# A change to a kernel

A Trainium2 kernel in Tile for eight cores. Each change is traced through the code before it is run; then its result is given, and at the end why.

## The inputs

From the reference program:

~~~python
kernel_name = 'mk_prb_d2_jaxref_r8_03e24e'
~~~

The reference program's inputs, by name, type and shape, before any split over the cores:

~~~text
L0_attn_x: bfloat16 [8, 256, 128]
L0_attn_Wq: bfloat16 [128, 128]
L0_attn_bq: bfloat16 [128]
L0_attn_Wk: bfloat16 [128, 128]
L0_attn_bk: bfloat16 [128]
L0_attn_Wv: bfloat16 [128, 128]
L0_attn_bv: bfloat16 [128]
L0_attn_Wo: bfloat16 [128, 128]
L0_attn_bo: bfloat16 [128]
L0_ffn_gate_w: bfloat16 [8, 128]
L0_ffn_experts_gate_up: bfloat16 [8, 352, 128]
L0_ffn_experts_down: bfloat16 [8, 128, 176]
L0_ffn_shared_gate_w: bfloat16 [352, 128]
L0_ffn_shared_up_w: bfloat16 [352, 128]
L0_ffn_shared_down_w: bfloat16 [128, 352]
L0_ffn_shared_expert_gate_w: bfloat16 [1, 128]
L1_attn_Wq: bfloat16 [128, 1024]
L1_attn_bq: bfloat16 [1024]
L1_attn_Wkv: bfloat16 [128, 256]
L1_attn_bkv: bfloat16 [256]
L1_attn_Wo: bfloat16 [1024, 128]
L1_ffn_wg_red: bfloat16 [16, 128]
L1_ffn_wg: bfloat16 [8, 16]
L1_ffn_w1: bfloat16 [8, 128, 512]
L1_ffn_b1: bfloat16 [8, 512]
L1_ffn_w2: bfloat16 [8, 512, 128]
L1_ffn_b2: bfloat16 [8, 128]
~~~

## The kernel

This version passes the check below.

~~~python
import math
from contextlib import ExitStack
import numpy as np
import concourse.bass as bass
from concourse import mybir
import ml_dtypes
AF = mybir.ActivationFunctionType
ALU = mybir.AluOpType
BF = mybir.dt.bfloat16
HF = mybir.dt.float16
F32 = mybir.dt.float32
I32 = mybir.dt.int32
AX = mybir.AxisListType
EN = mybir.EngineType
NEG = -1.0e30
CAP = 64
NDYN = 3
NS = (8 + NDYN) * CAP
def input_shard_spec():
    return {"L0_attn_x": (("core_a", "core_b", "hbm"), None, None)}
class _Table:
    def __init__(self):
        self.parts, self.at, self.n = [], {}, 0
    def add(self, name, a, kind="f16"):
        a = np.asarray(a, np.float32)
        full = np.zeros((128, a.shape[1]), np.float32)
        full[: a.shape[0]] = a
        if kind == "f16":
            bits = full.astype(np.float16).view(np.uint16)
        elif kind == "bf16":
            bits = full.astype(ml_dtypes.bfloat16).view(np.uint16)
        else:
            bits = full.view(np.uint16)
        self.at[name] = (self.n, bits.shape[1], kind)
        self.parts.append(bits)
        self.n += bits.shape[1]
        if self.n % 2:
            self.parts.append(np.zeros((128, 1), np.uint16))
            self.n += 1
    def array(self):
        return np.ascontiguousarray(np.concatenate(self.parts, 1)).view(np.float16)
    def views(self, tile):
        dts = {"f16": HF, "bf16": BF, "f32": F32}
        out = {}
        for k, (o, n, kind) in self.at.items():
            ap = tile[:, o:o + n]
            out[k] = ap if kind == "f16" else ap.bitcast(dts[kind])
        return out
def _tables():
    p = np.arange(128)
    ta = _Table()
    eye = np.eye(128, dtype=np.float32)
    ta.add("ident", eye)
    ta.add("nident", -eye)
    h = np.arange(16)
    i, j = h % 4, h // 4
    ta.add("hm", (p[:, None] // 8 == h), "f32")
    ta.add("aug", (p[:, None] == 32 * j + 8 * ((i + 1) % 4)), "f32")
    tb = _Table()
    q, k = p[:, None], p[None, :]
    tb.add("mask_qk", np.where(k <= q, 0.0, NEG), "bf16")
    tb.add("mask_kq", np.where(q <= k, 0.0, NEG), "bf16")
    tb.add("ones", np.ones((128, 128)))
    tb.add("triu", (q < k))
    pos = np.arange(256, dtype=np.float32)[:, None]
    inv = np.exp(-math.log(10000.0) * np.arange(0, 128, 2, dtype=np.float32) / 128).astype(np.float32)
    ang = pos * inv[None, :]
    pe = np.zeros((256, 128), np.float32)
    pe[:, 0::2] = np.sin(ang)
    pe[:, 1::2] = np.cos(ang)
    tb.add("peT", np.ascontiguousarray(pe.T))
    e = np.arange(8)
    tb.add("lte", (e[:, None] < e[None, :]))
    tb.add("lti", (e[:, None] <= e[None, :]))
    tb.add("lt64", 64.0 * (e[:, None] < e[None, :]))
    tb.add("eidx", e[:, None])
    tb.add("iota64", np.broadcast_to(64.0 * np.arange(1, 4), (128, 3)))
    tb.add("offs", np.concatenate([0.0 * e, 64.0 * e, 512.0 - 64.0 - 64.0 * e])[None, :])
    tb.add("rev", np.broadcast_to(8.0 - e, (128, 8)))
    tb.add("iotab", np.broadcast_to(np.array([0, 1, 2, 99]), (128, 4)))
    tb.add("slot", p[:, None] + 128.0 * np.arange(6)[None, :], "f32")
    tb.add("iota", np.broadcast_to(np.arange(NS), (128, NS)))
    return ta, tb
def kernel(tc, ins, outs):
    nc = tc.nc
    out = outs[0]
    V, S_, G, T = nc.vector, nc.scalar, nc.gpsimd, nc.tensor
    ta, tb = _tables()
    ta_d = nc.inline_tensor(ta.array(), name="ta")
    tb_d = nc.inline_tensor(tb.array(), name="tb")
    with (
        nc.allow_non_contiguous_dma(reason="small weights"),
        nc.allow_low_precision(reason="16-bit operands"),
        tc.sbuf_pool(name="w", bufs=1) as wp,
        tc.sbuf_pool(name="work", bufs=2) as kp,
        tc.psum_pool(name="ps_s", bufs=2) as ps_s,
        tc.psum_pool(name="ps_st", bufs=2) as ps_st,
        tc.psum_pool(name="ps_o", bufs=1) as ps_o,
        tc.psum_pool(name="ps_m", bufs=3) as ps_m,
        ExitStack() as stack,
    ):
        stack.enter_context(tc.manual_schedule(engines={EN.PE, EN.Activation, EN.DVE, EN.SP, EN.Pool}))
        cnt = [0]
        def sb(shape, dt=BF, name=None, pool=wp, **kw):
            cnt[0] += 1
            return pool.tile(list(shape), dt, name=name or f"t{cnt[0]}", **kw)
        def pm(shape, dt=F32, pool=ps_m, tag="m"):
            cnt[0] += 1
            return pool.tile(list(shape), dt, name=f"pm{cnt[0]}", tag=tag)
        def mm(o, l, r, start=False):
            T.matmul(o, l, r, start=start, stop=True, skip_group_check=True)
        def col(ap):
            return ap.rearrange("(o c) -> o c", o=1)
        x_in = sb([128, 2, 128], name="x_in")
        tat = sb([128, ta.n], HF, name="tat")
        w0 = sb([128, 4, 128], name="w0")
        rg = sb([9, 128], name="rg")
        rb = sb([2, 128], name="rb")
        rc_ = sb([11, 128], name="rc_")
        bo = sb([1, 128], name="bo")
        guT = sb([128, 2816], name="guT")
        sgu = sb([128, 2, 3, 128], name="sgu")
        sdn = sb([128, 352], name="sdn")
        nc.sync.dma_start(out=x_in[:], in_=ins["L0_attn_x"][0].rearrange("(p t) c -> p t c", t=2))
        nc.scalar.dma_start(out=tat[:], in_=ta_d[:])
        nc.sync.dma_start(out=w0[:, 1, :], in_=ins["L0_attn_Wk"][:, :])
        nc.scalar.dma_start(out=w0[:, 0, :], in_=ins["L0_attn_Wq"][:, :])
        nc.gpsimd.dma_start(out=rb[0:1, :], in_=col(ins["L0_attn_bq"]))
        nc.gpsimd.dma_start(out=rb[1:2, :], in_=col(ins["L0_attn_bk"]))
        nc.gpsimd.dma_start(out=rg[8:9, :], in_=ins["L0_ffn_shared_expert_gate_w"][:, :])
        nc.sync.dma_start(out=rg[0:8, :], in_=ins["L0_ffn_gate_w"][:, :])
        S_.preload_act_table_set("silu_and_others")
        nc.sync.dma_start_transpose(out=guT[:], in_=ins["L0_ffn_experts_gate_up"].rearrange("e i h -> (e i) h"))
        nc.sync.dma_start(out=w0[:, 2, :], in_=ins["L0_attn_Wv"][:, :])
        for w, nm in enumerate(("shared_gate_w", "shared_up_w")):
            src = ins["L0_ffn_" + nm][:, :]
            nc.sync.dma_start(out=sgu[:, w], in_=bass.AP(tensor=src.tensor, offset=src.offset,
                                                         ap=[[128, 128], [112 * 128, 3], [1, 128]]))
        nc.sync.dma_start(out=sdn[:], in_=ins["L0_ffn_shared_down_w"][:, :])
        nc.sync.dma_start(out=w0[:, 3, :], in_=ins["L0_attn_Wo"][:, :])
        nc.sync.dma_start(out=rc_[0:2, :], in_=ins["L1_attn_bkv"].rearrange("(h d) -> h d", d=128))
        nc.sync.dma_start(out=rc_[2:3, :], in_=col(ins["L0_attn_bv"]))
        nc.sync.dma_start(out=rc_[3:11, :], in_=ins["L1_attn_bq"].rearrange("(h d) -> h d", d=128))
        dnr = ins["L0_ffn_experts_down"].rearrange("e h i -> (e h) i")
        dA = sb([128, 8, 128], name="dA")
        dB = sb([128, 7, 128], name="dB")
        dC = sb([128, 8, 128], name="dC")
        nc.sync.dma_start_transpose(out=dA[:].rearrange("p e h -> p (e h)"), in_=dnr[:, 0:128])
        A = ta.views(tat)
        ident, nident = A["ident"], A["nident"]
        eps = sb([128, 1], F32, name="eps")
        V.memset(eps[:], 1e-5)
        junk = sb([128, 256], HF, name="junk")
        V.memset(junk[:].bitcast(F32), 0.0)
        mhalf = sb([128, 2], F32, name="mhalf")
        V.memset(mhalf[:], -0.5)
        onesb = sb([1, 128], HF, name="onesb")
        V.memset(onesb[:], 1.0)
        mx = sb([128, 4, 2, 128], HF, name="mx")
        V.memset(mx[:].bitcast(F32), 0.0)
        v0 = sb([128, 2, 16, 9], HF, name="v0")
        V.memset(v0[:, :, :, 8:9], 1.0)
        obank = ps_o.tile([128, 512], F32, name="obank", tag="o")
        fill = [True]
        def warm(n, bank=None):
            for _ in range(n):
                if bank is None:
                    mm(obank[:, 384:512], junk[:, 0:128], junk[:, 128:256], start=fill[0])
                    fill[0] = False
                else:
                    mm(bank[:], junk[:, 0:128], junk[:, 128:256], start=True)
        warm(32)
        def stats(src, tag):
            st = sb([128, 2, 6], F32, name=f"st{tag}")
            mv = sb([128, 2, 2], F32, name=f"mv{tag}")
            for t in range(2):
                V.bn_stats(st[:, t, :], src[:, t, :])
            for t in range(2):
                V.bn_aggr(mv[:, t, :], st[:, t, :])
            return mv
        def normalise(src, mv, rs, tag, dst):
            xn = sb([128, 2, 128], HF, name=f"xn{tag}")
            for t in range(2):
                V.tensor_scalar(xn[:, t, :], src[:, t, :], mv[:, t, 0:1], rs[:, t:t + 1], ALU.subtract, ALU.mult)
            pt = pm([128, 2, 128], HF)
            for t in range(2):
                T.transpose(pt[:, t, :], xn[:, t, :], ident)
            V.tensor_copy(dst, pt[:])
            return xn
        mv0 = stats(x_in, "0")
        rs0 = sb([128, 2], F32, name="rs0")
        ve0 = sb([128, 2], F32, name="ve0")
        V.tensor_scalar(ve0[:], mv0[:, :, 1], 1e-5, None, ALU.add)
        G.tensor_tensor(rs0[:], ve0[:], mhalf[:], ALU.pow)
        identb = sb([128, 128], name="identb")
        V.tensor_copy(identb[:], ident)
        xnT = sb([128, 256], HF, name="xnT")
        xn = normalise(x_in, mv0, rs0, "0", xnT[:].rearrange("c (t p) -> c t p", t=2))
        pgw = pm([128, 9])
        mm(pgw[:], rg[:], ident[0:9, 0:9], start=True)
        gwT = sb([128, 9], name="gwT")
        S_.copy(gwT[:], pgw[:])
        pb0 = pm([128, 2])
        mm(pb0[:], rb[:], ident[0:2, 0:2], start=True)
        b0 = sb([128, 2], F32, name="b0")
        S_.copy(b0[:], pb0[:])
        warm(4)
        hh = sb([128, 4, 12, CAP], HF, name="hh")
        pq = pm([128, 256])
        mm(pq[:], w0[:, 0, :], xnT[:], start=True)
        pk = pm([128, 256])
        mm(pk[:], w0[:, 1, :], xnT[:], start=True)
        qT0 = sb([128, 256], HF, name="qT0")
        kT0 = sb([128, 256], HF, name="kT0")
        kx = sb([128, 16, 256], HF, name="kx")
        V.tensor_scalar(qT0[:], pq[:], b0[:, 0:1], None, ALU.add)
        S_.activation(kT0[:], pk[:], AF.Identity, bias=b0[:, 1:2])
        pl = pm([128, 2, 9])
        for t in range(2):
            mm(pl[:, t, :], xnT[:, t * 128:(t + 1) * 128], gwT[:], start=(t == 0))
        warm(18)
        lg = sb([128, 2, 9], F32, name="lg")
        S_.copy(lg[:], pl[:])
        def mask_k(eng, i, j):
            h = 4 * j + i
            eng.tensor_scalar(kx[:, h, :], kT0[:], A["hm"][:, h:h + 1], A["aug"][:, h:h + 1], ALU.mult, ALU.add)
        heads = [(i, j) for i in range(4) for j in range(4)]
        for n in range(2):
            mask_k(V, *heads[n])
        for n in range(2, 16):
            mask_k(G, *heads[n])
        sc0 = 1.0 / math.sqrt(8.0)
        po = obank[:, 0:288].rearrange("p (t h d) -> p t h d", t=2, h=16)
        on = sb([128, 2, 16, 8], HF, name="on")
        qm = sb([128, 4, 256], HF, name="qm")
        def l0_s(i, j):
            pss = ps_s.tile([128, 2, 256], F32, name=f"s{i}{j}", tag="s")
            for qt in range(2):
                mm(pss[:, qt, :], qT0[:, qt * 128:(qt + 1) * 128], kx[:, 4 * j + i, :], start=(qt == 0))
            return pss
        def l0_m(i, j, pss):
            V.reduce_max(mx[:, i, :, 32 * j + 8 * ((i + 1) % 4)], pss[:], axis=AX.X)
        def l0_neg(i):
            pn = pm([128, 256])
            mm(pn[:], ident, qT0[:], start=True)
            for qt in range(2):
                mm(pn[:, qt * 128:(qt + 1) * 128], mx[:, i, qt, :], nident)
            S_.copy(qm[:, i, :], pn[:])
        pTs = {}
        def l0_exp(i, j):
            pst = ps_st.tile([128, 2, 256], F32, name=f"st{i}{j}", tag="st")
            for kt in range(2):
                mm(pst[:, kt, :], kx[:, 4 * j + i, kt * 128:(kt + 1) * 128], qm[:, i, :], start=(kt == 0))
            pT = sb([128, 2, 256], name=f"pT{i}{j}", pool=kp, tag="pT", bufs=3)
            S_.activation(pT[:], pst[:], AF.Exp, scale=sc0)
            pTs[i, j] = pT
        def l0_pv(i, j):
            h = 4 * j + i
            pT = pTs.pop((i, j))
            for qt in range(2):
                for kt in range(2):
                    mm(po[:, qt, h, :], pT[:, kt, qt * 128:(qt + 1) * 128], v0[:, kt, h, :],
                       start=((i, j) == heads[0] and qt == 0 and kt == 0))
        def l0_norm(i):
            rec = sb([128, 2, 4], F32, name=f"rec{i}")
            V.reciprocal(rec[:], po[:, :, i::4, 8])
            V.tensor_tensor(on[:, :, i::4, :], po[:, :, i::4, 0:8], rec[:].unsqueeze(3).to_broadcast([128, 2, 4, 8]), ALU.mult)
        suT = sb([128, 2, 3, 128], name="suT")
        dS = sb([128, 3, 128], name="dS")
        def shared_T(dst, src):
            p = pm([128, 3, 128], BF)
            for j in range(3):
                T.transpose(p[:, j, :], src(j), identb[:])
            S_.copy(dst, p[:])
        hT = sb([128, 15, 256], HF, name="hT")
        sg = sb([128, 15, 256], HF, name="sg")
        xw = sb([128, 9, 256], HF, name="xw")
        def up(o, which, c, src):
            if c < 8:
                e = c
                mm(o[:, :], guT[:, e * 352 + 176 * which:e * 352 + 176 * which + 128], src(e), start=True)
            elif c < 12:
                for s in range(2):
                    e = 2 * (c - 8) + s
                    f = e * 352 + 176 * which + 112
                    mm(o[64 * s:64 * s + 64, :], guT[:, f:f + 64], src(e), start=True)
            else:
                mm(o[:, :], suT[:, which, c - 12, :], src(8), start=True)
        PAIRS = [(0, 2), (2, 2), (4, 2), (6, 2), (8, 2), (10, 2), (12, 2), (14, 1)]
        def ffn_g(p):
            c, n = PAIRS[p]
            pg = pm([128, n, 256], pool=ps_st, tag="st")
            for s in range(n):
                up(pg[:, s, :], 0, c + s, lambda e: xnT[:])
            S_.activation(sg[:, c:c + n, :], pg[:], AF.Silu)
        def ffn_u(p):
            c, n = PAIRS[p]
            pu = pm([128, n, 256])
            for s in range(n):
                up(pu[:, s, :], 1, c + s, lambda e: xw[:, e, :])
            V.tensor_tensor(hT[:, c:c + n, :], sg[:, c:c + n, :], pu[:], ALU.mult)
        def down(pa, p):
            c0, n = PAIRS[p]
            for c in range(c0, c0 + n):
                for t in range(2):
                    ts = slice(t * 128, (t + 1) * 128)
                    if c < 8:
                        l, r = hT[0:112, c, ts], dA[0:112, c, :]
                    elif c < 12:
                        l, r = hT[:, c, ts], dB[:, 2 * (c - 8), :]
                    else:
                        k = 112 if c < 14 else 128
                        l, r = hT[0:k, c, ts], dS[0:k, c - 12, :]
                    mm(pa[:, t, :], l, r)
        top = sb([128, 2, 8], F32, name="top")
        for t in range(2):
            V.max(top[:, t, :], lg[:, t, 0:8])
        ex = sb([128, 2, 9], F32, name="ex")
        V.tensor_copy(ex[:, :, 8:9], lg[:, :, 8:9])
        V.tensor_tensor(ex[:, :, 0:8], lg[:, :, 0:8], top[:, :, 0:1].to_broadcast([128, 2, 8]), ALU.subtract)
        th = sb([128, 2, 9], F32, name="th")
        S_.activation(th[:], ex[:], AF.Tanh, scale=0.5)
        msk = sb([128, 2, 8], F32, name="msk")
        V.tensor_tensor(msk[:], lg[:, :, 0:8], top[:, :, 1:2].to_broadcast([128, 2, 8]), ALU.is_ge)
        s00 = l0_s(0, 0)
        l0_m(0, 0, s00)
        num = sb([128, 2, 9], F32, name="num")
        V.tensor_scalar(num[:], th[:], 1.0, None, ALU.add)
        den = sb([128, 2, 8], F32, name="den")
        V.tensor_scalar(den[:], th[:, :, 0:8], -1.0, 1.0, ALU.mult, ALU.add)
        V.reciprocal(den[:], den[:])
        s01 = l0_s(0, 1)
        ffn_g(0)
        ffn_g(1)
        l0_m(0, 1, s01)
        ee = sb([128, 2, 8], F32, name="ee")
        V.tensor_tensor(ee[:], num[:, :, 0:8], den[:], ALU.mult)
        wt = sb([128, 2, 9], HF, name="wt")
        V.tensor_scalar(wt[:, :, 8:9], num[:, :, 8:9], 0.5, None, ALU.mult)
        ssum = sb([128, 2], F32, name="ssum")
        V.reduce_sum(ssum[:], ee[:], axis=AX.X)
        V.tensor_tensor(ee[:], ee[:], msk[:], ALU.mult)
        V.reciprocal(ssum[:], ssum[:])
        s02 = l0_s(0, 2)
        ffn_g(2)
        V.tensor_tensor(wt[:, :, 0:8], ee[:], ssum[:].unsqueeze(2).to_broadcast([128, 2, 8]), ALU.mult)
        l0_m(0, 2, s02)
        s03 = l0_s(0, 3)
        ffn_g(3)
        shared_T(suT[:, 0], lambda j: sgu[:, 0, j, :])
        pwt = pm([9, 2, 128], HF)
        for t in range(2):
            T.transpose(pwt[:, t, :], wt[:, t, :], ident)
        wT = sb([9, 256], HF, name="wT")
        S_.copy(wT[:], pwt[:].rearrange("e t n -> e (t n)"))
        wd = tc.dram_tile([9, 256], HF, name="wd")
        wb = sb([128, 9, 256], HF, name="wb")
        nc.sync.dma_start(out=wd[:, :], in_=wT[:])
        nc.sync.dma_start(out=wb[:], in_=wd[:, :].partition_broadcast(128))
        nc.sync.dma_start_transpose(out=dB[:].rearrange("p e h -> p (e h)"), in_=bass.AP(
            tensor=dnr.tensor, offset=dnr.offset + 112, ap=[[176, 896], [1, 128]]))
        nc.sync.dma_start_transpose(out=dC[:].rearrange("p e h -> p (e h)"), in_=dnr[:, 48:176])
        b1s = sb([128, 512], name="b1s")
        b2f = sb([128, 128], name="b2f")
        G.memset(b1s[:], 0.0)
        G.memset(b2f[:], 0.0)
        for e in range(9):
            G.tensor_tensor(xw[:, e, :], xnT[:], wb[:, e, :], ALU.mult)
        l0_m(0, 3, s03)
        s10 = l0_s(1, 0)
        ffn_g(4)
        l0_m(1, 0, s10)
        pv = pm([128, 2, 128])
        for t in range(2):
            mm(pv[:, t, :], xnT[:, t * 128:(t + 1) * 128], w0[:, 2, :], start=(t == 0))
        S_.copy(v0[:, :, :, 0:8], pv[:].rearrange("p t (h d) -> p t h d", d=8))
        s11 = l0_s(1, 1)
        l0_neg(0)
        l0_m(1, 1, s11)
        ffn_g(5)
        s12 = l0_s(1, 2)
        ffn_g(6)
        l0_m(1, 2, s12)
        ffn_g(7)
        s13 = l0_s(1, 3)
        l0_m(1, 3, s13)
        S_.preload_act_table_set("natural_log_exp_and_others")
        shared_T(suT[:, 1], lambda j: sgu[:, 1, j, :])
        nc.sync.dma_start(out=bo[:], in_=col(ins["L0_attn_bo"]))
        wgr = sb([16, 128], name="wgr")
        nc.sync.dma_start(out=wgr[:], in_=ins["L1_ffn_wg_red"][:, :])
        wg = sb([8, 16], name="wg")
        nc.sync.dma_start(out=wg[:], in_=ins["L1_ffn_wg"][:, :])
        tbt = sb([128, tb.n], HF, name="tbt")
        nc.sync.dma_start(out=tbt[:], in_=tb_d[:])
        B = tb.views(tbt)
        wkv1 = sb([128, 256], name="wkv1")
        nc.sync.dma_start(out=wkv1[:], in_=ins["L1_attn_Wkv"][:, :])
        wq1 = sb([128, 1024], name="wq1")
        nc.sync.dma_start(out=wq1[:], in_=ins["L1_attn_Wq"][:, :])
        wo1 = sb([128, 8, 128], name="wo1")
        nc.sync.dma_start(out=wo1[:], in_=ins["L1_attn_Wo"].rearrange("(h d) e -> d h e", d=128))
        nc.sync.dma_start(out=b1s[0:8, :], in_=ins["L1_ffn_b1"][:, :])
        nc.sync.dma_start(out=b2f[0:8, :], in_=ins["L1_ffn_b2"][:, :])
        w1 = sb([128, 8, 512], name="w1")
        nc.sync.dma_start(out=w1[:], in_=ins["L1_ffn_w1"].rearrange("e c f -> c e f"))
        w2 = sb([128, 8, 4, 128], name="w2")
        nc.sync.dma_start(out=w2[:], in_=ins["L1_ffn_w2"].rearrange("e (p k) c -> p e k c", k=4))
        prc = pm([128, 11])
        mm(prc[:], rc_[:], ident[0:11, 0:11], start=True)
        bc = sb([128, 11], F32, name="bc")
        S_.copy(bc[:], prc[:])
        bk1 = sb([128, 1], F32, name="bk1")
        S_.mul(bk1[:], bc[:, 0:1], 1.0 / math.sqrt(128.0))
        bkv1, bv0, bq1 = bc[:, 0:2], bc[:, 2:3], bc[:, 3:11]
        G.tensor_copy(dB[64:128, 0:7:2, :], dC[64:128, 1:8:2, :])
        P1 = sb([128, 8, 512], HF, name="P1")
        peq = sb([128, 8, 256], HF, name="peq")
        for h in range(8):
            G.tensor_scalar(peq[:, h, :], B["peT"], bq1[:, h:h + 1], None, ALU.add)
        G.memset(P1[:, :, 0:128], 0.0)
        vw = sb([128, 2, 8, 128], HF, name="vw")
        E64 = sb([128, 12, CAP], HF, name="E64")
        G.memset(E64[:], 0.0)
        G.tensor_copy(E64[0:8, 0:8, :], ident[0:8, 0:8].unsqueeze(2).to_broadcast([8, 8, CAP]))
        pa = None
        l0_m(*heads[8], l0_s(*heads[8]))
        for n, (i, j) in enumerate(heads):
            if n < 7:
                l0_m(*heads[9 + n], l0_s(*heads[9 + n]))
            l0_exp(i, j)
            if n < 8:
                if n == 2:
                    shared_T(dS[:], lambda j: sdn[:, 112 * j:112 * j + 128])
            if n in (1, 5, 9):
                l0_neg(1 + n // 4)
            if n == 7:
                pa = pm([128, 2, 128], pool=ps_s, tag="s")
                mm(pa[:, 0, :], onesb[:], bo[:], start=True)
                mm(pa[:, 1, :], onesb[:], bo[:])
            if 7 <= n < 15:
                ffn_u(n - 7)
            if n >= 9:
                down(pa, n - 9)
            if n > 1:
                l0_pv(*heads[n - 2])
            if n in (6, 10, 14):
                l0_norm(n // 4 - 1)
            if n == 6:
                wgf = sb([8, 16], F32, name="wgf")
                ss = sb([8, 1], F32, name="ss")
                V.tensor_tensor(wgf[:], wg[:], wg[:], ALU.mult)
                V.reduce_sum(ss[:], wgf[:], axis=AX.X)
                V.tensor_scalar(ss[:], ss[:], 1e-8, None, ALU.max)
            if n == 8:
                S_.activation(ss[:], ss[:], AF.Ln)
                S_.activation(ss[:], ss[:], AF.Exp, scale=-0.5)
                wgu = sb([8, 16], HF, name="wgu")
                V.tensor_scalar(wgu[:], wg[:], ss[:], None, ALU.mult)
            if n == 10:
                pgu = pm([16, 8])
                mm(pgu[:], wgu[:], ident[0:8, 0:8], start=True)
                wguT = sb([16, 8], HF, name="wguT")
                V.tensor_copy(wguT[:], pgu[:])
            if n == 12:
                pgm = pm([128, 8])
                mm(pgm[:], wgr[:], wguT[:], start=True)
                gm = sb([128, 8], HF, name="gm")
                V.tensor_copy(gm[:], pgm[:])
        l0_pv(*heads[14])
        down(pa, 7)
        l0_pv(*heads[15])
        l0_norm(3)
        fb = pm([128, 128])
        warm(8, fb)
        pot = pm([128, 2, 128], HF)
        oT = [sb([128, 128], HF, name=f"oT{t}") for t in range(2)]
        for t in range(2):
            T.transpose(pot[:, t, :], on[:, t].rearrange("p h d -> p (h d)"), ident)
        S_.activation(oT[0][:], pot[:, 0, :], AF.Identity, bias=bv0)
        V.tensor_scalar(oT[1][:], pot[:, 1, :], bv0, None, ALU.add)
        warm(3, fb)
        x1 = sb([128, 2, 128], F32, name="x1")
        st1 = sb([128, 2, 6], F32, name="st1")
        mv1 = sb([128, 2, 2], F32, name="mv1")
        for t in range(2):
            mm(pa[:, t, :], oT[t][:], w0[:, 3, :])
        for t in range(2):
            V.tensor_tensor(x1[:, t, :], pa[:, t, :], x_in[:, t, :], ALU.add)
        for t in range(2):
            V.bn_stats(st1[:, t, :], x1[:, t, :])
        for t in range(2):
            V.bn_aggr(mv1[:, t, :], st1[:, t, :])
        warm(25, fb)
        rs1 = sb([128, 2], F32, name="rs1")
        ve1 = sb([128, 2], F32, name="ve1")
        S_.activation(ve1[:], mv1[:, :, 1], AF.Ln, bias=eps[:])
        S_.activation(rs1[:], ve1[:], AF.Exp, scale=-0.5)
        ynT = sb([128, 256], HF, name="ynT")
        yn = sb([128, 2, 128], HF, name="yn")
        for t in range(2):
            V.tensor_scalar(yn[:, t, :], x1[:, t, :], mv1[:, t, 0:1], rs1[:, t:t + 1], ALU.subtract, ALU.mult)
        pyn = pm([128, 2, 128], HF)
        for t in range(2):
            T.transpose(pyn[:, t, :], yn[:, t, :], ident)
        warm(4, fb)
        S_.copy(ynT[:].rearrange("c (p t) -> c t p", t=2), pyn[:])
        qT = sb([128, 8, 256], HF, name="qT")
        k1 = sb([128, 256], HF, name="k1")
        v1 = sb([128, 256], HF, name="v1")
        sc1 = 1.0 / math.sqrt(128.0)
        def q_pair(h, on_act):
            pq1 = pm([128, 2, 256])
            for s in range(2):
                mm(pq1[:, s, :], wq1[:, (h + s) * 128:(h + s + 1) * 128], ynT[:], start=(s == 0))
            if on_act:
                mm(pq1[:], ident, peq[:, h:h + 2, :])
                S_.copy(qT[:, h:h + 2, :], pq1[:])
            else:
                V.tensor_tensor(qT[:, h:h + 2, :], peq[:, h:h + 2, :], pq1[:], ALU.add)
        GR = [(1, 0, 2), (1, 2, 2), (0, 0, 4), (1, 4, 2), (1, 6, 2), (0, 4, 4)]
        nm = sb([128, 16], F32, name="nm")
        rsum = sb([128, 16], F32, name="rsum")
        Pq = sb([128, 6, 512], HF, name="Pq")
        ss_ = {}
        def gcol(g):
            return sum(n for _, _, n in GR[:g])
        def scores(g):
            qt, h0, n = GR[g]
            w = 512 // n
            pool, tag = ((ps_s, "s"), (ps_st, "st"))[g % 2]
            pss = pm([128, n, w], pool=pool, tag=tag)
            for s in range(n):
                mm(pss[:, s, :], qT[:, h0 + s, qt * 128:qt * 128 + 128], k1[:, 0:w], start=(s == 0))
            mm(pss[:, :, w - 128:w], ident, B["mask_qk"].unsqueeze(1).to_broadcast([128, n, 128]))
            ss_[g] = pss
        def rowmax(g):
            c, n = gcol(g), GR[g][2]
            V.reduce_max(nm[:, c:c + n], ss_[g][:], axis=AX.X, negate=True)
        def expo(g):
            c, n = gcol(g), GR[g][2]
            w = 512 // n
            for s in range(n):
                S_.activation(Pq[:, g, s * w:(s + 1) * w], ss_[g][:, s, :], AF.Exp, bias=nm[:, c + s:c + s + 1],
                              accum_out=rsum[:, c + s:c + s + 1])
        def recip(g):
            c, n = gcol(g), GR[g][2]
            V.reciprocal(rsum[:, c:c + n], rsum[:, c:c + n])
        def scale(g, eng):
            c, n = gcol(g), GR[g][2]
            w = 512 // n
            if eng is V:
                recip(g)
            for s in range(n):
                p = Pq[:, g, s * w:(s + 1) * w]
                eng.tensor_scalar(p, p, rsum[:, c + s:c + s + 1], None, ALU.mult)
        pts = {}
        def turn(g):
            n = GR[g][2]
            w = 512 // n
            pt = pm([128, n, w], HF)
            for s in range(n):
                for kt in range(w // 128):
                    o = w - 128 * (kt + 1)
                    lo = s * w + kt * 128
                    T.transpose(pt[:, s, o:o + 128], Pq[:, g, lo:lo + 128], ident)
            pts[g] = pt
        def turned(g, on_act):
            qt, h0, n = GR[g]
            src = pts[g][:]
            if qt == 0:
                dst = P1[:, h0:h0 + 4, 256:384]
            else:
                base = P1[:, h0:h0 + 2, 128:256]
                dst = bass.AP(tensor=base.tensor, offset=base.offset, ap=[base.ap[0], [512, 2], [256, 2], [1, 128]])
                src = src.rearrange("p s (b q) -> p s b q", b=2)
            (S_.copy if on_act else V.tensor_copy)(dst, src)
        def l1_vw(kt, hf, on_act):
            pvw = pm([128, 512])
            mm(pvw[:], v1[:, kt * 128:(kt + 1) * 128], wo1[:, hf * 4:hf * 4 + 4, :].rearrange("d h e -> d (h e)"),
               start=True)
            (S_.copy if on_act else V.tensor_copy)(vw[:, kt, hf * 4:hf * 4 + 4, :], pvw[:].rearrange("p (h e) -> p h e", e=128))
        acc = obank[:, 0:256].rearrange("p (t c) -> p t c", t=2)
        first = [True]
        def l1_pv(h):
            for t in range(2):
                mm(acc[:, t, :], P1[:, h, 256 + t:512:2], vw[:, 0, h, :], start=first[0])
                first[0] = False
                mm(acc[:, t, :], P1[:, h, t:256:2], vw[:, 1, h, :])
        xg = sb([128, NS], HF, name="xg")
        def gather(lo, hi):
            pxg = pm([128, hi - lo])
            for t in range(2):
                mm(pxg[:], yn[:, t, :], D[:, t, lo:hi], start=(t == 0))
            V.tensor_copy(xg[:, lo:hi], pxg[:])
        pk1 = pm([128, 256])
        mm(pk1[:], wkv1[:, 0:128], ynT[:], start=True)
        mm(pk1[:], ident, B["peT"])
        S_.activation(k1[:], pk1[:], AF.Identity, bias=bk1[:], scale=sc1)
        q_pair(0, True)
        q_pair(2, False)
        pv1 = pm([128, 256])
        mm(pv1[:], wkv1[:, 128:256], ynT[:], start=True)
        S_.activation(v1[:], pv1[:], AF.Identity, bias=bkv1[:, 1:2])
        pl1 = pm([128, 2, 8], pool=ps_s, tag="s")
        for t in range(2):
            mm(pl1[:, t, :], ynT[:, t::2], gm[:], start=(t == 0))
        m1 = sb([128, 2], F32, name="m1")
        V.reduce_max(m1[:], pl1[:], axis=AX.X)
        l1 = sb([128, 2, 8], F32, name="l1")
        scores(0)
        V.tensor_tensor(l1[:], pl1[:], m1[:].unsqueeze(2).to_broadcast([128, 2, 8]), ALU.subtract)
        rowmax(0)
        l1_vw(0, 0, True)
        scores(1)
        rev = B["rev"].unsqueeze(1).to_broadcast([128, 2, 8])
        ohr = sb([128, 2, 8], HF, name="ohr")
        V.scalar_tensor_tensor(ohr[:], l1[:], 0.0, rev, ALU.is_ge, ALU.mult)
        rowmax(1)
        om = sb([128, 2], HF, name="om")
        V.reduce_max(om[:], ohr[:], axis=AX.X)
        expo(0)
        scores(2)
        q_pair(4, True)
        rowmax(2)
        oh = sb([128, 2, 8], HF, name="oh")
        V.tensor_tensor(oh[:], om[:].unsqueeze(2).to_broadcast([128, 2, 8]), rev, ALU.is_equal)
        q_pair(6, False)
        expo(1)
        pcn = pm([8, 1])
        for t in range(2):
            mm(pcn[:], oh[:, t, :], B["ones"][:, 0:1], start=(t == 0))
        scores(3)
        rowmax(3)
        expo(2)
        l1_vw(1, 0, True)
        cmp = sb([8, 3], HF, name="cmp")
        V.tensor_tensor(cmp[:], B["iota64"][0:8, :], pcn[:].to_broadcast([8, 3]), ALU.is_lt)
        scores(4)
        scale(0, V)
        rowmax(4)
        expo(3)
        nb = sb([8, 1], HF, name="nb")
        V.reduce_sum(nb[:], cmp[:], axis=AX.X)
        scores(5)
        warm(8)
        turn(0)
        prk = pm([128, 2, 3, 8])
        for t in range(2):
            mm(prk[:, t], onesb[:], B["offs"][0:1, :], start=(t == 0))
            mm(prk[:, t, 0, :], B["triu"], oh[:, t, :])
        mm(prk[:, 1, 0, :], B["ones"], oh[:, 0, :])
        for t in range(2):
            mm(prk[:, t, 2, :], nb[:].to_broadcast([8, 128]), B["lt64"][0:8, :])
        pbs = pm([8, 2])
        mm(pbs[:, 0:1], B["lte"][0:8, :], nb[:], start=True)
        mm(pbs[:, 1:2], B["lti"][0:8, :], nb[:])
        scale(1, V)
        px = sb([128, 2, 3, 8], F32, name="px")
        V.tensor_tensor(px[:], prk[:], oh[:].unsqueeze(2).to_broadcast([128, 2, 3, 8]), ALU.mult)
        rowmax(5)
        expo(4)
        expo(5)
        pr = sb([128, 2, 3], F32, name="pr")
        V.reduce_sum(pr[:], px[:], axis=AX.X)
        recip(2)
        scale(2, G)
        bs = sb([8, 2], F32, name="bs")
        V.tensor_copy(bs[:], pbs[:])
        ps = sb([128, 2], F32, name="ps")
        V.scalar_tensor_tensor(ps[:], pr[:, :, 0], 64.0, pr[:, :, 2], ALU.is_ge, ALU.mult)
        V.tensor_tensor(pr[:, :, 1], pr[:, :, 0], pr[:, :, 1], ALU.add)
        Eg = sb([8, 4], HF, name="Eg")
        V.tensor_scalar(Eg[:], B["iotab"][0:8, :], bs[:, 0:1], None, ALU.is_ge)
        V.tensor_tensor(ps[:], ps[:], pr[:, :, 1], ALU.add)
        E = sb([8, 4], HF, name="E")
        V.scalar_tensor_tensor(E[:], B["iotab"][0:8, :], bs[:, 1:2], Eg[:], ALU.is_lt, ALU.mult)
        turn(1)
        psh = sb([128, 2], HF, name="psh")
        V.tensor_copy(psh[:], ps[:])
        D = sb([128, 2, NS], HF, name="D")
        for t in range(2):
            V.tensor_scalar(D[:, t, :], B["iota"], ps[:, t:t + 1], None, ALU.is_equal)
        warm(14)
        ppb = pm([128, 2, 128], pool=ps_s, tag="s")
        for t in range(2):
            mm(ppb[:, t, :], psh[:, t:t + 1].to_broadcast([128, 128]), ident, start=(t == 0))
        pei = pm([1, 4])
        mm(pei[:], B["eidx"][0:8, :], E[:], start=True)
        turned(0, False)
        ei = sb([1, 4], I32, name="ei")
        V.tensor_copy(ei[:], pei[:])
        V.tensor_copy(E64[0:8, 8:12, :], E[:].unsqueeze(2).to_broadcast([8, 4, CAP]))
        turned(1, False)
        gather(0, 512)
        warm(6)
        turn(2)
        turned(2, False)
        e1 = sb([128, 2, 8], F32, name="e1")
        S_.activation(e1[:], l1[:], AF.Exp)
        S_.preload_act_table_set("gelu_and_others")
        pbc = sb([128, 256], HF, name="pbc")
        S_.copy(pbc[:], ppb[:].rearrange("p t n -> p (t n)"))
        scale(3, V)
        scale(4, V)
        scale(5, V)
        w1d = sb([128, NDYN, 512], name="w1d")
        w2d = sb([128, NDYN, 4, 128], name="w2d")
        for b in range(NDYN):
            e = nc.sync.value_load(ei[0:1, b:b + 1], min_val=0, max_val=7)
            nc.sync.dma_start(out=w1d[:, b, :], in_=ins["L1_ffn_w1"][bass.ds(e, 1)].rearrange("o c f -> c (o f)"))
            nc.sync.dma_start(out=w2d[:, b], in_=ins["L1_ffn_w2"][bass.ds(e, 1)].rearrange("o (p k) c -> p (o k) c", k=4))
        def w1k(b, k):
            return w1[:, b, k::4] if b < 8 else w1d[:, b - 8, k::4]
        def w2k(b, k):
            return w2[:, b, k, :] if b < 8 else w2d[:, b - 8, k, :]
        E64f = E64[:].rearrange("e b s -> e (b s)")
        y = sb([128, 6, 128], HF, name="y")
        DT = sb([128, 6, 256], HF, name="DT")
        def ffn1_up(b0_, n, m, k, pool, tag):
            ph = pm([128, n * CAP], pool=pool, tag=tag)
            mm(ph[:], b1s[:, k::4], E64f[:, b0_ * CAP:(b0_ + n) * CAP], start=True)
            for b in range(b0_, b0_ + m):
                mm(ph[:, (b - b0_) * CAP:(b - b0_ + 1) * CAP], w1k(b, k), xg[:, b * CAP:(b + 1) * CAP])
            S_.activation(hh[:, k, b0_:b0_ + n, :].rearrange("p b s -> p (b s)"), ph[:], AF.Gelu)
        def ffn1_bias(py, b0_, n):
            for j in range(n // 2):
                lo = (b0_ + 2 * j) * CAP
                mm(py[:, j, :], E64f[:, lo:lo + 128], b2f[:], start=(j == 0))
        def ffn1_down(py, b0_, m, k):
            for b in range(b0_, b0_ + m):
                h = 64 * (b % 2)
                mm(py[h:h + 64, (b - b0_) // 2, :], hh[:, k, b, :], w2k(b, k))
        def slots(j):
            return G.tensor_scalar(DT[:, j, :], pbc[:], B["slot"][:, j:j + 1], None, ALU.is_equal)
        s1 = sb([128, 2], F32, name="s1")
        sc = sb([128, 2], F32, name="sc")
        V.reduce_sum(s1[:], e1[:], axis=AX.X)
        for j in range(6):
            hold = slots(j)
        V.reciprocal(sc[:], s1[:])
        ffn1_up(0, 8, 8, 0, ps_st, "st")
        l1_vw(0, 1, True)
        ffn1_up(0, 8, 8, 1, ps_s, "s")
        for h in range(4):
            l1_pv(h)
        turn(3)
        turned(3, False)
        gather(512, NS)
        ffn1_up(0, 8, 8, 2, ps_st, "st")
        l1_vw(1, 1, True)
        turn(4)
        turned(4, False)
        ffn1_up(0, 8, 8, 3, ps_s, "s")
        ffn1_up(8, 4, NDYN, 0, ps_st, "st")
        turn(5)
        turned(5, False)
        for h in range(4, 6):
            l1_pv(h)
        pyA = pm([128, 4, 128])
        ffn1_bias(pyA, 0, 8)
        ffn1_up(8, 4, NDYN, 1, ps_s, "s")
        pyB = pm([128, 2, 128])
        ffn1_bias(pyB, 8, 4)
        for h in range(6, 8):
            l1_pv(h)
        xs = sb([128, 2, 128], F32, name="xs")
        V.tensor_tensor(xs[:], acc[:], x1[:], ALU.add)
        ffn1_up(8, 4, NDYN, 2, ps_st, "st")
        ffn1_up(8, 4, NDYN, 3, ps_s, "s")
        for k in range(4):
            ffn1_down(pyA, 0, 8, k)
        V.tensor_copy(y[:, 0:4, :], pyA[:])
        for k in range(4):
            ffn1_down(pyB, 8, NDYN, k)
        S_.copy(y[:, 4:6, :], pyB[:])
        pcb = pm([128, 2, 128])
        mine = sb([128, 2, 128], name="mine")
        for t in range(2):
            for j in range(4):
                mm(pcb[:, t, :], DT[:, j, t * 128:(t + 1) * 128], y[:, j, :], start=(t == 0 and j == 0))
        for t in range(2):
            for j in range(4, 6):
                mm(pcb[:, t, :], DT[:, j, t * 128:(t + 1) * 128], y[:, j, :])
        for t in range(2):
            V.scalar_tensor_tensor(mine[:, t, :], pcb[:, t, :], sc[:, t:t + 1], xs[:, t, :], ALU.mult, ALU.add)
        stack.close()
        tc.hold_ready_signals([list(range(8))], behind=hold.ins)
        ev = [sb([64, 8, 256], name=f"every{i}") for i in range(2)]
        mi = mine[:].rearrange("p t c -> p (t c)")
        with tc.collective(replica_groups=[list(range(8))], shared_outs=[e[:] for e in ev], sems=2) as co:
            for i in range(2):
                co.remote_dma_broadcast_einops(ev[i][:], mi[64 * i:64 * i + 64], remote_sem=co.sems[i],
                                               repeat="R p f -> S p R f")
            for i in range(2):
                co.wait_inc(co.sems[i], 16, acquire=[ev[i][:]])
        for i in range(2):
            nc.sync.dma_start(out=out[:, 128 * i:128 * i + 128, :].rearrange("r (p t) c -> p r (t c)", t=2), in_=ev[i][:])
~~~

## The check

Each version is built for the chip and then run in the instruction-level simulator with its race detector on. The run must end, and the outputs must be finite and agree with the reference within bounds. A version can fail by a data race, a semaphore race, a deadlock, NaN or inf, wrong values, a read of memory that it has not written, or a refusal by the build. The simulator fills memory that was never written with NaN and refuses most reads of bytes that still belong to an earlier tile. Tile gives a tile its slot at its first write; tiles of one tag take their slots in the order in which the code first writes them, while other ready work may be reordered; a deadlock over slots is found when the kernel is built.

## Change 1, to the kernel above

~~~diff
--- before.py
+++ after.py
@@ -117,10 +117,10 @@
         rg = sb([9, 128], name="rg")
         rb = sb([2, 128], name="rb")
         rc_ = sb([11, 128], name="rc_")
-        bo = sb([1, 128], name="bo")
+        bo = sb([128, 128], name="bo")
         guT = sb([128, 2816], name="guT")
-        sgu = sb([128, 2, 3, 128], name="sgu")
-        sdn = sb([128, 352], name="sdn")
+        suT = sb([128, 2, 352], name="suT")
+        dS = sb([128, 3, 128], name="dS")
         nc.sync.dma_start(out=x_in[:], in_=ins["L0_attn_x"][0].rearrange("(p t) c -> p t c", t=2))
         nc.scalar.dma_start(out=tat[:], in_=ta_d[:])
         nc.sync.dma_start(out=w0[:, 1, :], in_=ins["L0_attn_Wk"][:, :])
@@ -133,10 +133,7 @@
         nc.sync.dma_start_transpose(out=guT[:], in_=ins["L0_ffn_experts_gate_up"].rearrange("e i h -> (e i) h"))
         nc.sync.dma_start(out=w0[:, 2, :], in_=ins["L0_attn_Wv"][:, :])
         for w, nm in enumerate(("shared_gate_w", "shared_up_w")):
-            src = ins["L0_ffn_" + nm][:, :]
-            nc.sync.dma_start(out=sgu[:, w], in_=bass.AP(tensor=src.tensor, offset=src.offset,
-                                                         ap=[[128, 128], [112 * 128, 3], [1, 128]]))
-        nc.sync.dma_start(out=sdn[:], in_=ins["L0_ffn_shared_down_w"][:, :])
+            nc.sync.dma_start_transpose(out=suT[:, w, :], in_=ins["L0_ffn_" + nm][:, :])
         nc.sync.dma_start(out=w0[:, 3, :], in_=ins["L0_attn_Wo"][:, :])
         nc.sync.dma_start(out=rc_[0:2, :], in_=ins["L1_attn_bkv"].rearrange("(h d) -> h d", d=128))
         nc.sync.dma_start(out=rc_[2:3, :], in_=col(ins["L0_attn_bv"]))
@@ -154,8 +151,9 @@
         V.memset(junk[:].bitcast(F32), 0.0)
         mhalf = sb([128, 2], F32, name="mhalf")
         V.memset(mhalf[:], -0.5)
-        onesb = sb([1, 128], HF, name="onesb")
+        onesb = sb([128, 128], HF, name="onesb")
         V.memset(onesb[:], 1.0)
+        V.memset(bo[:].bitcast(F32), 0.0)
         mx = sb([128, 4, 2, 128], HF, name="mx")
         V.memset(mx[:].bitcast(F32), 0.0)
         v0 = sb([128, 2, 16, 9], HF, name="v0")
@@ -192,8 +190,6 @@
         ve0 = sb([128, 2], F32, name="ve0")
         V.tensor_scalar(ve0[:], mv0[:, :, 1], 1e-5, None, ALU.add)
         G.tensor_tensor(rs0[:], ve0[:], mhalf[:], ALU.pow)
-        identb = sb([128, 128], name="identb")
-        V.tensor_copy(identb[:], ident)
         xnT = sb([128, 256], HF, name="xnT")
         xn = normalise(x_in, mv0, rs0, "0", xnT[:].rearrange("c (t p) -> c t p", t=2))
         pgw = pm([128, 9])
@@ -240,12 +236,16 @@
             return pss
         def l0_m(i, j, pss):
             V.reduce_max(mx[:, i, :, 32 * j + 8 * ((i + 1) % 4)], pss[:], axis=AX.X)
-        def l0_neg(i):
+        def l0_neg(i, on_act):
             pn = pm([128, 256])
-            mm(pn[:], ident, qT0[:], start=True)
+            if on_act:
+                mm(pn[:], ident, qT0[:], start=True)
             for qt in range(2):
-                mm(pn[:, qt * 128:(qt + 1) * 128], mx[:, i, qt, :], nident)
-            S_.copy(qm[:, i, :], pn[:])
+                mm(pn[:, qt * 128:(qt + 1) * 128], mx[:, i, qt, :], nident, start=(not on_act and qt == 0))
+            if on_act:
+                S_.copy(qm[:, i, :], pn[:])
+            else:
+                V.tensor_tensor(qm[:, i, :], qT0[:], pn[:], ALU.add)
         pTs = {}
         def l0_exp(i, j):
             pst = ps_st.tile([128, 2, 256], F32, name=f"st{i}{j}", tag="st")
@@ -265,13 +265,6 @@
             rec = sb([128, 2, 4], F32, name=f"rec{i}")
             V.reciprocal(rec[:], po[:, :, i::4, 8])
             V.tensor_tensor(on[:, :, i::4, :], po[:, :, i::4, 0:8], rec[:].unsqueeze(3).to_broadcast([128, 2, 4, 8]), ALU.mult)
-        suT = sb([128, 2, 3, 128], name="suT")
-        dS = sb([128, 3, 128], name="dS")
-        def shared_T(dst, src):
-            p = pm([128, 3, 128], BF)
-            for j in range(3):
-                T.transpose(p[:, j, :], src(j), identb[:])
-            S_.copy(dst, p[:])
         hT = sb([128, 15, 256], HF, name="hT")
         sg = sb([128, 15, 256], HF, name="sg")
         xw = sb([128, 9, 256], HF, name="xw")
@@ -279,13 +272,16 @@
             if c < 8:
                 e = c
                 mm(o[:, :], guT[:, e * 352 + 176 * which:e * 352 + 176 * which + 128], src(e), start=True)
+            elif c < 12 and which == 0:
+                base = guT[:, 2 * (c - 8) * 352 + 112:2 * (c - 8) * 352 + 176]
+                mm(o[:, :], bass.AP(tensor=base.tensor, offset=base.offset, ap=[base.ap[0], [352, 2], [1, 64]]), src(0), start=True)
             elif c < 12:
                 for s in range(2):
                     e = 2 * (c - 8) + s
                     f = e * 352 + 176 * which + 112
                     mm(o[64 * s:64 * s + 64, :], guT[:, f:f + 64], src(e), start=True)
             else:
-                mm(o[:, :], suT[:, which, c - 12, :], src(8), start=True)
+                mm(o[:, :], suT[:, which, 112 * (c - 12):112 * (c - 12) + 128], src(8), start=True)
         PAIRS = [(0, 2), (2, 2), (4, 2), (6, 2), (8, 2), (10, 2), (12, 2), (14, 1)]
         def ffn_g(p):
             c, n = PAIRS[p]
@@ -347,7 +343,6 @@
         l0_m(0, 2, s02)
         s03 = l0_s(0, 3)
         ffn_g(3)
-        shared_T(suT[:, 0], lambda j: sgu[:, 0, j, :])
         pwt = pm([9, 2, 128], HF)
         for t in range(2):
             T.transpose(pwt[:, t, :], wt[:, t, :], ident)
@@ -375,7 +370,7 @@
             mm(pv[:, t, :], xnT[:, t * 128:(t + 1) * 128], w0[:, 2, :], start=(t == 0))
         S_.copy(v0[:, :, :, 0:8], pv[:].rearrange("p t (h d) -> p t h d", d=8))
         s11 = l0_s(1, 1)
-        l0_neg(0)
+        l0_neg(0, False)
         l0_m(1, 1, s11)
         ffn_g(5)
         s12 = l0_s(1, 2)
@@ -385,8 +380,9 @@
         s13 = l0_s(1, 3)
         l0_m(1, 3, s13)
         S_.preload_act_table_set("natural_log_exp_and_others")
-        shared_T(suT[:, 1], lambda j: sgu[:, 1, j, :])
-        nc.sync.dma_start(out=bo[:], in_=col(ins["L0_attn_bo"]))
+        for j in range(3):
+            nc.sync.dma_start_transpose(out=dS[:, j, :], in_=ins["L0_ffn_shared_down_w"][:, 112 * j:112 * j + 128])
+        nc.sync.dma_start(out=bo[0:1, :], in_=col(ins["L0_attn_bo"]))
         wgr = sb([16, 128], name="wgr")
         nc.sync.dma_start(out=wgr[:], in_=ins["L1_ffn_wg_red"][:, :])
         wg = sb([8, 16], name="wg")
@@ -429,11 +425,8 @@
             if n < 7:
                 l0_m(*heads[9 + n], l0_s(*heads[9 + n]))
             l0_exp(i, j)
-            if n < 8:
-                if n == 2:
-                    shared_T(dS[:], lambda j: sdn[:, 112 * j:112 * j + 128])
             if n in (1, 5, 9):
-                l0_neg(1 + n // 4)
+                l0_neg(1 + n // 4, True)
             if n == 7:
                 pa = pm([128, 2, 128], pool=ps_s, tag="s")
                 mm(pa[:, 0, :], onesb[:], bo[:], start=True)
@@ -473,12 +466,12 @@
         l0_norm(3)
         fb = pm([128, 128])
         warm(8, fb)
-        pot = pm([128, 2, 128], HF)
+        pot = [pm([128, 128], HF) for t in range(2)]
         oT = [sb([128, 128], HF, name=f"oT{t}") for t in range(2)]
         for t in range(2):
-            T.transpose(pot[:, t, :], on[:, t].rearrange("p h d -> p (h d)"), ident)
-        S_.activation(oT[0][:], pot[:, 0, :], AF.Identity, bias=bv0)
-        V.tensor_scalar(oT[1][:], pot[:, 1, :], bv0, None, ALU.add)
+            T.transpose(pot[t][:], on[:, t].rearrange("p h d -> p (h d)"), ident)
+        S_.activation(oT[0][:], pot[0][:], AF.Identity, bias=bv0)
+        V.tensor_scalar(oT[1][:], pot[1][:], bv0, None, ALU.add)
         warm(3, fb)
         x1 = sb([128, 2, 128], F32, name="x1")
         st1 = sb([128, 2, 6], F32, name="st1")
@@ -647,7 +640,7 @@
         turn(0)
         prk = pm([128, 2, 3, 8])
         for t in range(2):
-            mm(prk[:, t], onesb[:], B["offs"][0:1, :], start=(t == 0))
+            mm(prk[:, t], onesb[:], B["offs"], start=(t == 0))
             mm(prk[:, t, 0, :], B["triu"], oh[:, t, :])
         mm(prk[:, 1, 0, :], B["ones"], oh[:, 0, :])
         for t in range(2):
~~~

### Trace

1. The diff in order, no judgement.
 - `bo` goes from [1,128] to [128,128].
 - `sgu` and `sdn` are gone. `suT` is now [128,2,352] and `dS` [128,3,128], both declared early in pool `w`.
 - Two `dma_start_transpose` on nc.sync fill `suT[:, w, :]`.
 - `onesb` becomes [128,128], and a memset of `bo` is added on the Vector engine.
 - `identb` and its copy are removed.
 - `l0_neg` gains `on_act`. The False form drops the q matmul, moves the start flag and adds q on the Vector engine.
 - `shared_T` and its three calls are removed (tag "m", PE, ScalarE).
 - `up` for c 8..11 with which 0 becomes one matmul with a hand-built stationary AP. For c 12..14 `suT` is sliced.
 - Three transposing DMAs fill `dS`; the `bo` DMA targets row 0.
 - `pot` becomes two tiles of tag "m".
 - The `offs` matmul contracts over 128 rows.

2. `bo`: does any row reach the matmul unwritten? `V.memset(bo[:].bitcast(F32), 0.0)` covers 64 fp32 words, that is all 128 bf16 columns on 128 partitions. The DMA `out=bo[0:1, :]` comes later in the code and overlaps row 0, so Tile orders it behind the memset. The readers `mm(pa[:, 0, :], onesb[:], bo[:], start=True)` and its t=1 twin then sum row 0 plus 127 zero rows, which equals the bias. `onesb` is wholly set to 1.0. The 0.0 rows keep NaN out of the sum.

3. `B["offs"]`: the whole view is now read. `add` builds `full = np.zeros((128, a.shape[1]))` and fills only the first a.shape[0] rows, here one row of 24 values. Rows 1..127 are zero and arrive with the `tbt` DMA. The product still gives each partition the row of offsets. Out `prk[:, t]` is 3×8 = 24 columns against 24. No other use of `onesb` is printed.

4. `suT` contents. The old source AP took rows p + 112·j for j = 0..2, the last being 127 + 224 = 351, so the weight has 352 rows of 128. The new transpose puts row r into column r. The slice for c=12 is 0:128, for c=13 112:240, for c=14 224:352. These are the same rows as the old blocks, ending exactly at 352, and both w values are written.

5. Is that transpose legal? The Trainium skill's DMA page asks for an HWDGE issuer, an SBUF destination, a 2-byte dtype, a multiple of 16 and 32-byte alignment. The issuer is nc.sync. 352 = 22·16. The w=1 slice begins at 704 bytes = 22·32. The dtype is bf16, since the old plain sync DMA into bf16 tiles could not cast. The 352 rows are not a multiple of 128, unlike 2816, 1024 and 896 of the other transposes, but the stated constraint is 16.

6. `dS`: j = 0, 1, 2 reads columns 0:128, 112:240, 224:352 of the down weight, 128 rows each, into 256-byte slices. The transpose gives dS[i, j, h] = down[h, 112j+i], as the PE transposes did. Readers come in `down` for c 12..14, with k = 112, 112, 128; all 128 partitions are written. Tile makes those matmuls wait for the DMAs.

7. Two transposing streams in flight? The DMA page says that transposes from different streams corrupt each other. Every transpose printed is on nc.sync, so there is one stream. As for the remote writes: the ready signals are held behind `hold`, the last `slots`, which reads `pbc`. That comes through `ps`, `yn`, `x1` and `pa`, hence through the matmuls that read `suT`, `dS`, `dA` and `dB`. `dC` is read by the Pool copy ahead on the same queue. Every transpose has thus landed first.

8. Removed names. `identb` was read only in `shared_T`; `sgu` and `sdn` only in its lambdas. The `if n < 8` block vanishes whole. `suT` is bound before `up` is defined. No dangling use is found.

9. The stationary AP. For c=8, base starts at 112 and blocks begin at 112 and 464, 64 columns each: experts 0 and 1. For c=11, base is 6·352+112 = 2224, the second block 2576..2639, inside 2816. Output partitions 0..63 are the even expert and 64..127 the odd one, as in the two-matmul form. `src(0)` is `xnT[:]` whatever e is, because `ffn_g` passes `lambda e: xnT[:]`. `ffn_u` uses `which` 1 and keeps two matmuls. Legality: dim 0 is `base.ap[0]`, and later dims step 352 and 1 within a row, which suits the rule that partitions come from dim 0 alone. Columns are 128 in all. Whether the builder accepts two free dims in a stationary operand is not shown; nothing printed refuses it.

10. `pg` flags: s=0 and s=1 each write a 1 KiB half of one bank with start=True. The second clears the first half's bits, not its data, and nothing accumulates afterwards.

11. `l0_neg(0, False)`. qt=0 starts, clearing the bank's bits, and writes columns 0:128. qt=1 has start=False; its columns' bits are clear, so it overwrites. This holds the negated maxima, transposed. `V.tensor_tensor(qm[:, 0, :], qT0[:], pn[:], ALU.add)` has one PSUM input and one SBUF input, which is allowed, and yields q − max. For i = 1, 2, 3 (n = 1, 5, 9) on_act is True: q first with start, then both halves accumulate, as before.

12. Could the Vector queue stall there? Vector order is l0_m(0,3), l0_m(1,0), this add, l0_m(1,1). PE order is s11, then the pn matmuls, needing `mx[:, 0]` from the four earlier l0_m. The add waits only on PE work already ahead of its dependents. s11 holds an "s" slot until l0_m(1,1); s12 waits for s10's slot, freed by l0_m(1,0) before the add. No cycle.

13. Tag "m" with three slots around `pot`. `fb` holds one from warm(8) to warm(4). The tiles before it, pu(6) and pu(7), are freed by the Vector products at n = 13 and 14, so pot[0] and pot[1] take those two. `pyn` waits for a `pot` slot, freed by the `oT` reads, which precede the `pa` matmuls that `pyn` depends on anyway. All three slots are in use briefly without a circle. The two readers, ScalarE and VectorE, now sit in separate banks. Fewer "m" tiles exist earlier, so those waits only shrink.

14. Space: 1536 + 704 + 256 bytes leave, `suT` shrinks by 128, and nothing of note grows.

15. Weighing. Every hunk closes on values, coverage and order. The riskiest access is the two-block stationary read of `guT`, closed by `ap=[base.ap[0], [352, 2], [1, 64]]` lying inside the 2816 written columns. What remains is a builder objection to that AP or to the 352-row transpose. The forecast is a pass.

Verdict before the run: it passes the check (chance of passing: 87 in 100).

### Result

The version was refused by the build.

~~~text
AssertionError: matmul: the stationary operand (lhsT) lowers to [[2816, 128], [352, 2], [1, 64]], which must be a [K, M] pattern with exactly one free dimension (got 3 dims including the partition dim); slice or rearrange lhsT so its free dims merge (the compiler back end: "RHS AP can only have one free dimension")
~~~

## Trying a fix

The message names a matmul whose stationary operand is [[2816, 128], [352, 2], [1, 64]]. The pair [2816, 128] is the row length and partitions of guT; [352, 2] and [1, 64] come from the new branch `elif c < 12 and which == 0:`. Two runs of 64 columns start 352 apart, so they cannot merge into one step, and outside DoubleRow mode a stationary operand may have only one free dimension. `ffn_g(4)` reaches the branch first, at c = 8; c = 9, 10 and 11 build the same shape. Step 9 left this acceptance open. A repair can load each expert's 64 columns as its own operand. The `elif c < 12:` branch below already does so for both values of `which`; packing the columns first would need another tile and copies. No other printed stationary operand has two unmerged free dimensions.

~~~diff
--- before.py
+++ after.py
@@ -273,7 +273,4 @@
                 e = c
                 mm(o[:, :], guT[:, e * 352 + 176 * which:e * 352 + 176 * which + 128], src(e), start=True)
-            elif c < 12 and which == 0:
-                base = guT[:, 2 * (c - 8) * 352 + 112:2 * (c - 8) * 352 + 176]
-                mm(o[:, :], bass.AP(tensor=base.tensor, offset=base.offset, ap=[base.ap[0], [352, 2], [1, 64]]), src(0), start=True)
             elif c < 12:
                 for s in range(2):
~~~

With the branch gone, c = 8 to 11 take two matmuls of one free dimension, 64 columns each, into partitions 0..63 and 64..127, as the passing kernel did. Their start flags cover different quadrants. No tile or byte is added. The refusal came at `ffn_g(4)`, after both suT transposes were traced; the dS transposes, the wider bo and the split pot were not yet reached. They trace clean, so a pass is likely. Chance of passing: 88 in 100.

The patched version passed the check.

The run confirms that the patched version builds and passes the check; it was not run on a chip. The patch cures the fault and gives up the merged gate matmul for c = 8 to 11. Packing the two runs into a contiguous tile would be another place to mend. The forecast's "the wider bo and the split pot were not yet reached" is false for `bo`: its tile and memset are traced before `ffn_g(4)`; only its DMA and reads come later.

## Why change 1 failed

The deciding rule comes from the message: a stationary operand, outside DoubleRow mode, is a [K, M] pattern with exactly one free dimension. Two free dimensions, each of more than one element, merge only if the outer step equals the inner step times the inner count. Before the change, the loop protected these lines: each of its matmuls took `guT[:, f:f + 64]`, a single unit-step run.

On a chip. The build refuses this version, so no program exists and nothing reaches a chip.

The trace in hindsight. Step 9 reached the exact operand and let it go: "Whether the builder accepts two free dims in a stationary operand is not shown; nothing printed refuses it." It tested the AP against the partition rule and the bounds, which say nothing about how many free dimensions a stationary operand may have, and then took silence as leave. The code held a hint: the other `lhsT` operands printed collapse to one free dimension, as plain slices, single strides such as `ynT[:, t::2]`, or broadcasts of one column, while a pattern whose free dimensions do not merge, such as `B["mask_qk"].unsqueeze(1).to_broadcast([128, n, 128])`, stands on the moving side. Step 15 named this read as the riskiest, closed it by the bounds alone, and left the builder's objection as a mere remainder, so its claim that every hunk closes was false.

Step 13 holds: with `fb` in one of three "m" slots and two `pot` tiles in the others, the wait for `pyn` was rightly found harmless. The patched version keeps the rest of the change.

To carry over. When a change gives a matmul's stationary operand, outside DoubleRow mode, a new pattern, hand-built or sliced, check that its free dimensions merge into one (which needs the outer step equal to inner step times inner count); staying inside the written columns is not enough.
